# A change to a kernel

A Trainium2 kernel in raw Bass. Each change is traced through the code before it is run; then its result is given, and at the end why.

## The inputs

The reference program's inputs, by name, type and shape:

~~~text
x: float32 [256, 512]
src: int32 [8192]
dst: int32 [8192]
L0_gnn_W: float32 [512, 512]
L0_gnn_b: float32 [512]
L0_gnn_diffusion_weights: float32 [4]
L0_mix_w_qkv: float32 [1536, 512]
L0_mix_w_out: float32 [512, 512]
L0_mix_gamma: float32 [512]
L0_ffn_w_gating: float32 [512, 16]
L0_ffn_w1: float32 [16, 512, 64]
L0_ffn_w2: float32 [16, 64, 512]
L1_gnn_W1: float32 [512, 512]
L1_gnn_a_src1: float32 [8, 64]
L1_gnn_a_dst1: float32 [8, 64]
L1_gnn_b1: float32 [512]
L1_gnn_g1: float32 [512]
L1_gnn_beta1: float32 [512]
L1_gnn_W2: float32 [512, 512]
L1_gnn_a_src2: float32 [1, 512]
L1_gnn_a_dst2: float32 [1, 512]
L1_gnn_b2: float32 [512]
L1_gnn_g2: float32 [512]
L1_gnn_beta2: float32 [512]
L1_mix_W_qkv: float32 [512, 1536]
L1_mix_W_out: float32 [512, 512]
L1_mix_b_out: float32 [512]
L1_ffn_Wr: float32 [512, 8]
L1_ffn_br: float32 [8]
L1_ffn_W1: float32 [8, 512, 64]
L1_ffn_b1: float32 [8, 64]
L1_ffn_W2: float32 [8, 64, 512]
L1_ffn_b2: float32 [8, 512]
~~~

## The kernel

This version passes the check below. Parts that the changes do not touch are left out, as marked.

~~~python
import concourse.bass as bass
from concourse import mybir
from contextlib import ExitStack
def gps_two_layers(nc, A, out):
    f32, bf16, f32r = mybir.dt.float32, mybir.dt.bfloat16, mybir.dt.float32r
    i32, u32 = mybir.dt.int32, mybir.dt.uint32
    ALU, ACT, AX = mybir.AluOpType, mybir.ActivationFunctionType, mybir.AxisListType
    P = 128
    N, D = A["x"].shape
    T = N // P
    C = D // P
    EDGES = A["src"].shape[0]
    ET = EDGES // P
    H, HD = 8, 64
    STEPS = A["diffusion"].shape[0] - 1
    EXPERTS = (16, 8)
# ... lines 17 to 24 left out
    with ctx:
        def sb(name, shape, dt=f32):
            return ctx.enter_context(nc.sbuf_tensor(name, shape, dt))
        def sem(name):
            return ctx.enter_context(nc.semaphore(name))
# ... lines 30 to 41 left out
        U = len(units)
        class Weight:
# ... lines 44 to 46 left out
            def at(self, c, c0=0, c1=None):
# ... lines 48 to 50 left out
                return tuple(w[:, slot, o % UNIT:o % UNIT + n] for w in (w_hi, w_lo))
# ... lines 52 to 58 stand in the diff
        w_router = sb("w_router", [P, C, EXPERTS[1]])
        narrow_hi = sb("narrow_hi", [P, 2, C, EXPERTS[0]], f32r)
        narrow_lo = sb("narrow_lo", [P, 2, C, EXPERTS[0]], f32r)
        row_names = ["b_gnn0", "gamma0", "b1", "g1", "beta1", "b2", "g2", "beta2", "b_out1"]
        rows = sb("rows", [P, len(row_names), D])
        row = {n: rows[:, i, :] for i, n in enumerate(row_names)}
# ... lines 65 to 67 left out
        b_down1 = sb("b_down1", [EXPERTS[1], D])
        b_down_hi = sb("b_down_hi", [EXPERTS[1], D], f32r)
        b_down_lo = sb("b_down_lo", [EXPERTS[1], D], f32r)
        att1 = sb("att1", [P, 2, C])
        att2 = sb("att2", [P, 2, C])
        ident = sb("ident", [P, P])
        ones = sb("ones", [P, P])
        before = sb("before", [P, P])
# ... lines 76 to 84 left out
        xa = sb("xa", [P, T, D])
        xb = sb("xb", [P, T, D])
        xn = sb("xn", [P, T, D])
# ... lines 88 to 91 left out
        ek = sb("ek", [P, T, D])
        ekT = sb("ekT", [P, C, N])
        qT = ekT
# ... lines 95 to 105 left out
        mixed = v
        count = sb("count", [P, T, N])
        countT = sb("countT", [P, T, N])
        linked = sb("linked", [P, T, N], f32r)
        far = sb("far", [P, T, N])
        hx = sb("hx", [P, T, H, HD + 1])
        h2 = ek
        g_a = hr
        g_b = diffused
        x1g = q
# ... lines 116 to 120 left out
        rows_hi = sb("rows_hi", [EXPERTS[0], 2, N], f32r)
        rows_lo = sb("rows_lo", [EXPERTS[0], 2, N], f32r)
        alT_hi, alT_lo = rows_hi[0:H, :, :], rows_lo[0:H, :, :]
        mT_hi, mT_lo = rows_hi[0:H, 0, :], rows_lo[0:H, 0, :]
        gateT_hi, gateT_lo = rows_hi[:, 1, :], rows_lo[:, 1, :]
        mx = sb("mx", [P, T, H])
# ... lines 127 to 130 left out
        mv = sb("mv", [P, T, 2])
        veps = sb("veps", [P, T])
        rstd = sb("rstd", [P, T])
# ... lines 134 to 138 left out
        degree = sb("degree", [P, T])
# ... lines 140 to 152 left out
        bank = [ctx.enter_context(nc.psum_tensor(f"bank{i}", [P, 512], f32)) for i in range(8)]
# ... lines 154 to 160 stand in the diff
        k_full, kmax_ready, ekT_ready, ek_full, ek_ready = (sem(n) for n in
            ["k_full", "kmax_ready", "ekT_ready", "ek_full", "ek_ready"])
        q_full, q_shifted, q_exp, q_ready, qT_full, qT_ready = (sem(n) for n in
            ["q_full", "q_shifted", "q_exp", "q_ready", "qT_full", "qT_ready"])
        v_full, v_ready, ctx_full, ctx_ready = (sem(n) for n in
            ["v_full", "v_ready", "ctx_full", "ctx_ready"])
        yT_full, yT_rounded, yT_ready, o_full, mix_ready = (sem(n) for n in
            ["yT_full", "yT_rounded", "yT_ready", "o_full", "mix_ready"])
        onehot_used = sem("onehot_used")
        onehot_ready, count_full, count_ready, countT_full, linked_ready, countT_ready = (sem(n) for n in
# ... lines 171 to 175 left out
        gate_ready, gateT_full, gateT_rounded, gateT_ready, spread_full = (sem(n) for n in
            ["gate_ready", "gateT_full", "gateT_rounded", "gateT_ready", "spread_full"])
        up_full, up_ready, gated, hid_rounded, hid_ready, down_full = (sem(n) for n in
            ["up_full", "up_ready", "gated", "hid_rounded", "hid_ready", "down_full"])
        wa_full, wa_read, wa_ready, al_full, al_ready, alT_full, alT_rounded, alT_ready = (sem(n) for n in
            ["wa_full", "wa_read", "wa_ready", "al_full", "al_ready", "alT_full", "alT_rounded", "alT_ready"])
        src_full, max_ready, mT_full, mT_rounded, mT_ready, hx_full, hx_ready = (sem(n) for n in
# ... lines 183 to 192 stand in the diff
                     "out0": (o_full, 2), "up0": (up_full, 4), "down0": (down_full, 2), "gat1": (hx_full, 2),
                     "k1": (k_full, 4), "q1": (q_full, 4), "v1": (v_full, 4), "out1": (o_full, 4),
# ... lines 195 to 199 left out
        def _(sp):
            for t in range(T):
                sp.dma_start(xa[:, t, :], A["x"][t * P:(t + 1) * P, :]).then_inc(x_in, 16)
            def load(u0, u1):
                for u in range(u0, u1):
                    if u >= RAWS:
                        sp.wait_ge(lo_ready, u - RAWS + 1)
                    sp.dma_start(raw[:, u % RAWS, :], units[u][1]).then_inc(raw_in[u % RAWS], 16)
# ... lines 208 to 215 left out
            sp.dma_start(b_router[:, :], A["b_router"].partition_broadcast(P)).then_inc(small_in, 16)
            sp.dma_start(b_up1[:, :], A["b_up1"]).then_inc(small_in, 16)
            sp.dma_start(b_down1[:, :], A["b_down1"]).then_inc(small_in, 16)
            sp.dma_start(w_router[:, :, :], A["router"]).then_inc(small_in, 16)
            for a, n in enumerate(("a_src1", "a_dst1")):
                sp.dma_start(att1[:, a, :], A[n]).then_inc(small_in, 16)
            for a, n in enumerate(("a_src2", "a_dst2")):
# ... lines 223 to 233 stand in the diff
            sp.wait_ge(stored, 16 * T)
        SMALLS = 16 * (2 + len(row_names) + 8)
        @block.gpsimd
        def _(pool):
# ... lines 238 to 242 left out
            def fill(dst, base, pattern, cm):
                then(nc.gpsimd.affine_select(out=dst, in_=dst.bitcast(f32), compare_op=ALU.not_equal, fill=1.0,
                                             base=base, pattern=pattern, channel_multiplier=cm))
# ... lines 246 to 255 left out
            def split(u0, u1):
                for u in range(u0, u1):
                    pool.wait_ge(hi_ready, u + 1)
                    nc.gpsimd.tensor_tensor(w_lo[:, u % SLOTS, :], raw[:, u % RAWS, :],
                                            w_hi[:, u % SLOTS, :].bitcast(f32), ALU.subtract).then_inc(lo_ready, 1)
# ... lines 261 to 263 left out
            then(nc.gpsimd.affine_select(out=before[:, :], in_=ones[:, :], compare_op=ALU.is_gt, fill=0.0,
                                         base=0, pattern=[[1, P]], channel_multiplier=-1))
# ... lines 266 to 276 left out
            nc.gpsimd.memset(hx[:, :, :, HD:HD + 1], 1.0).then_inc(consts, 1)
            split(8, 14)
            roots(1)
            split(14, 16)
# ... lines 281 to 287 stand in the diff
            roots(6)
        @block.scalar
        def _(act):
            def copy(dst, src):
                return nc.scalar.activation(dst, src, ACT.Copy)
            def hi(u0, u1):
                for u in range(u0, u1):
                    act.wait_ge(raw_in[u % RAWS], 16 * (u // RAWS + 1))
                    if u >= SLOTS:
                        act.wait_ge(*last_read[units[u - SLOTS][0]])
                    copy(w_hi[:, u % SLOTS, :], raw[:, u % RAWS, :]).then_inc(hi_ready, 1)
            def xT_part(i, banks):
                for t in range(T):
                    act.wait_ge(xT_full, T * i + t + 1)
                    if i and t == 0:
                        act.wait_ge(*xT_read[i])
                    copy(xT_hi[:, :, t * P:(t + 1) * P], bank[banks[t]][:, :].rearrange("p (c n) -> p c n", c=C))\
                        .then_inc(xT_rounded, 1)
# ... lines 306 to 316 left out
            def mix_v(L, banks):
                for t in range(T):
                    act.wait_ge(v_full, 2 * L + t + 1)
                    if L:
                        act.wait_ge(ctx_full, 1)
                    copy(v[:, t, :], bank[banks[t]][:, :]).then_inc(v_ready, 1)
            def yT_part(L, banks):
                for j in range(2):
                    act.wait_ge(yT_full, 2 * L + j + 1)
                    if L:
                        act.wait_ge(o_full, 2)
                    copy(yT_hi[:, 2 * j:2 * j + 2, :], bank[banks[j]][:, :].rearrange("p (c n) -> p c n", c=2))\
                        .then_inc(yT_rounded, 1)
            def gate_exp(L):
                act.wait_ge(shift_ready, L + 1)
# ... lines 332 to 339 stand in the diff
                    nc.scalar.activation(cur_hi[:, (i + 1) % 2, t, :], bank[banks[t]][:, :], ACT.Copy,
                                         scale=degree[:, t:t + 1]).then_inc(cur_rounded, 1)
            def gateT_part(L, b):
                act.wait_ge(gateT_full, L + 1)
                copy(gateT_hi[0:EXPERTS[L], :], bank[b][0:EXPERTS[L], 0:N]).then_inc(gateT_rounded, 1)
# ... lines 345 to 365 left out
            for t in range(T):
                act.wait_ge(ek_full, t + 1)
                copy(ek[:, t, :], bank[4 + t][:, :]).then_inc(ek_ready, 1)
            for j in range(2):
                act.wait_ge(qT_full, j + 1)
                copy(qT[:, 2 * j:2 * j + 2, :], bank[j][:, :].rearrange("p (c n) -> p c n", c=2)).then_inc(qT_ready, 1)
            for t in range(T):
                act.wait_ge(count_full, 1)
                copy(count[:, t, :], half(2 + t, 0)).then_inc(count_ready, 1)
            act.wait_ge(countT_full, 1)
            copy(countT[:, :, :], bank[7][:, :].rearrange("p (c n) -> p c n", c=T)).then_inc(countT_ready, 1)
            yT_part(0, (4, 5))
            act.wait_ge(degree_ready, 1)
            diffuse(0, (2, 3))
            hi(14, 16)
            diffuse(1, (6, 7))
            wa_part(0)
# ... lines 383 to 389 stand in the diff
            hi(16, 18)
# ... lines 391 to 408 left out
            act.wait_ge(wa_full, 2)
            for j in range(4):
                act.wait_ge(dst_full, j + 1)
                for s in range(T):
                    for h in range(2):
# ... lines 414 to 436 stand in the diff
            xT_part(3, (0, 1))
            act.wait_ge(al_full, 2)
            copy(al[:, :, 0:2], bank[6][:, 0:2 * T].rearrange("p (t n) -> p t n", t=T)).then_inc(al_ready, 1)
            act.wait_ge(alT_full, 2)
            copy(alT_hi[0:1, :, :], bank[7][0:1, :].rearrange("p (a n) -> p a n", a=2)).then_inc(alT_rounded, 1)
            act.wait_ge(al_ready, 2)
            act.wait_ge(src_full, 5)
            for s in range(T):
                nc.scalar.activation(logit[:, s, 0, :], half(6, 0), ACT.Identity,
# ... lines 446 to 457 stand in the diff
            act.wait_ge(gexp_ready, 2)
# ... lines 459 to 465 left out
        def _(dve):
            n = [0]
            V = nc.vector
            def go(ins):
                n[0] += 1
                ins.then_inc(dve_step, 1)
                return ins
            def settle():
                dve.wait_ge(dve_step, n[0])
            def variance(i, t, src):
                go(V.bn_stats(stats[:, t, :], src))
                settle()
                go(V.bn_aggr(mv[:, t, :], stats[:, t, :]))
                settle()
                if i:
                    dve.wait_ge(rstd_ready, T * (i - 1) + t + 1)
                V.tensor_scalar(veps[:, t:t + 1], mv[:, t, 1:2], EPS, None, ALU.add).then_inc(var_ready, 1)
            def norm_rows(i, dst, src, t, s=None):
                dve.wait_ge(rstd_ready, T * i + t + 1)
                ins = V.tensor_scalar(dst, src, mv[:, t, 0:1], rstd[:, t:t + 1], ALU.subtract, ALU.mult)
                return ins.then_inc(s, 1) if s else go(ins)
            def xT_part(i, banks):
                for t in range(T):
                    dve.wait_ge(xT_rounded, T * i + t + 1)
                    cols = slice(t * P, (t + 1) * P)
                    V.tensor_tensor(xT_lo[:, :, cols], bank[banks[t]][:, :].rearrange("p (c n) -> p c n", c=C),
                                    xT_hi[:, :, cols].bitcast(f32), ALU.subtract).then_inc(xT_ready, 1)
            def yT_part(L, banks):
                for j in range(2):
                    dve.wait_ge(yT_rounded, 2 * L + j + 1)
                    V.tensor_tensor(yT_lo[:, 2 * j:2 * j + 2, :],
                                    bank[banks[j]][:, :].rearrange("p (c n) -> p c n", c=2),
                                    yT_hi[:, 2 * j:2 * j + 2, :].bitcast(f32), ALU.subtract).then_inc(yT_ready, 1)
            def small_split(hi, lo, src):
                go(V.tensor_copy(hi, src))
                settle()
                V.tensor_tensor(lo, src, hi.bitcast(f32), ALU.subtract).then_inc(narrow_ready, 1)
# ... lines 503 to 509 left out
            def q_shift(L, banks):
                for t in range(T):
                    dve.wait_ge(q_full, 2 * L + t + 1)
                    src = bank[banks[t]][:, :].rearrange("p (h n) -> p h n", h=H)
                    go(V.tensor_reduce(qmax[:, t, :], src, AX.X, ALU.max))
                    settle()
                    V.tensor_tensor(q[:, t, :].rearrange("p (h n) -> p h n", h=H), src,
                                    bc(qmax[:, t, :], [P, H, HD]), ALU.subtract).then_inc(q_shifted, 1)
# ... lines 518 to 667 left out
            for t in range(T):
                norm_rows(0, xn[:, t, :], xa[:, t, :], t, xn_ready)
# ... lines 670 to 675 stand in the diff
            def onehots(j0, j1):
                for j in range(j0, j1):
                    if j >= RING:
                        dve.wait_ge(onehot_used, j - RING + 1)
                    for a in range(2):
# ... lines 681 to 702 stand in the diff
                    .then_inc(cur_ready, 1)
# ... lines 704 to 725 stand in the diff
            STEPB = ((2, 3), (6, 7), (2, 3))
            def diffuse(i):
# ... lines 728 to 735 left out
                for t in range(T):
                    src = bank[STEPB[i][t]][:, :]
                    dve.wait_ge(step_full, T * i + t + 1)
# ... lines 739 to 744 stand in the diff
                    go(V.tensor_tensor(sl, sl, ident[:, :], ALU.add))
            settle()
            go(V.tensor_scalar(far[:, :, :], count[:, :, :], 0.0, -FAR, ALU.is_equal, ALU.mult))
            for t in range(T):
                dve.wait_ge(o_full, t + 1)
# ... lines 750 to 793 left out
            for j in range(4):
# ... lines 795 to 805 left out
                ins.then_inc(max_ready, 1)
            dve.wait_ge(max_ready, 4)
            dve.wait_ge(al_ready, 1)
            go(V.tensor_tensor(mx[:, :, :], mx[:, :, :], al[:, :, H:2 * H], ALU.add))
            settle()
# ... lines 811 to 887 stand in the diff
                                          op0=ALU.add, op1=ALU.max, accum_out=mx[:, t, 0:1]))
# ... lines 889 to 892 left out
            V.scalar_tensor_tensor(mz[:, :, 0:1], mx[:, :, 0:1], SLOPE, mx[:, :, 0:1], ALU.mult, ALU.max)\
                .then_inc(max_ready, 1)
# ... lines 895 to 898 left out
            dve.wait_ge(mT_rounded, 2)
            V.tensor_tensor(mT_lo[0:1, :], bank[5][0:1, 0:N], mT_hi[0:1, :].bitcast(f32), ALU.subtract)\
                .then_inc(mT_ready, 1)
            dve.wait_ge(max_full, 5)
            for s in range(T):
                V.tensor_tensor(logit[:, s, 0, :], logit[:, s, 0, :], half(7, 0), ALU.subtract).then_inc(shifted, 1)
            for s in range(T):
# ... lines 906 to 922 stand in the diff
            xT_part(4, (3, 4))
# ... lines 924 to 926 left out
            for t in range(T):
                dve.wait_ge(down_full, 2 + t + 1)
                V.tensor_tensor(xa[:, t, :], bank[3 + t][:, :], xb[:, t, :], ALU.add).then_inc(out_ready, 1)
        @block.tensor
        def _(pe):
            mm = nc.tensor.matmul
            def product(dst, lhs, rhs, k):
                for c in range(k):
                    ins = mm(dst, lhs(c), rhs(c), start=c == 0, stop=c == k - 1)
                return ins
            def split_product(dst, lhs, rhs, k, waits=None):
                for c in range(k):
                    (l_hi, l_lo), (r_hi, r_lo) = lhs(c), rhs(c)
                    mm(dst, l_hi, r_hi, start=c == 0, stop=False)
                    mm(dst, l_hi, r_lo, start=False, stop=False)
                    ins = mm(dst, l_lo, r_hi, start=False, stop=c == k - 1)
                return ins
            def xT_at(c, t=None):
                cols = slice(0, N) if t is None else slice(t * P, (t + 1) * P)
                return xT_hi[:, c, cols], xT_lo[:, c, cols]
            def weights_in(w):
                pe.wait_ge(lo_ready, w.first + w.units)
            def xT_made(i, src, banks, after=()):
                for t in range(T):
                    pe.wait_ge(xn_ready, T * i + t + 1)
                    for s, nn in after:
                        pe.wait_ge(s, nn)
                    for c in range(C):
# ... lines 955 to 967 stand in the diff
                weights_in(w)
                for m in range(C):
                    ins = split_product(half(4 + m // 2, m % 2), lambda c: w.at(c, m * P, (m + 1) * P), xT_at, C)
                    if m % 2:
                        ins.then_inc(full, 1)
            def ek_made(L, banks):
                for t in range(T):
                    for m in range(C):
                        ins = nc.tensor.transpose(bank[banks[t]][:, m * P:(m + 1) * P], ekT[:, m, t * P:(t + 1) * P],
                                                  ident[:, :])
                    ins.then_inc(ek_full, 1)
            def qT_made(banks):
                for j in range(2):
# ... lines 981 to 985 left out
                    ins.then_inc(qT_full, 1)
            def context(b):
                for m in range(C):
# ... lines 989 to 999 stand in the diff
            def attn_out(name, banks):
                w = Weight(name)
# ... lines 1002 to 1009 left out
            def positions(L, b):
                E2 = 2 * EXPERTS[L]
                E = EXPERTS[L]
# ... lines 1013 to 1015 left out
                mm(bank[b][:, E2:2 * E2], before[:, :], mask[:, 1, 0:E2], start=False, stop=True)
# ... lines 1017 to 1031 stand in the diff
                    if m % 2:
                        ins.then_inc(spread_full, 1)
            def up(name, m0, m1):
                w = Weight(name)
                weights_in(w)
                for m in range(m0, m1):
                    ins = split_product(half(m // 2, m % 2), lambda c: w.at(c, m * P, (m + 1) * P), xT_at, C)
                    if m % 2:
                        ins.then_inc(up_full, 1)
# ... lines 1041 to 1053 left out
            def logits(b, L, i):
                E = EXPERTS[L]
                for t in range(T):
                    pe.wait_ge(xT_ready, T * i + t + 1)
                    ins = split_product(bank[b][:, t * E:(t + 1) * E], lambda c: xT_at(c, t),
# ... lines 1059 to 1065 stand in the diff
                                  (lambda m: att2[:, :, m]) if g else (lambda m: attblk[:, m, :]), C)
                ins.then_inc(wa_full, 1)
# ... lines 1068 to 1094 left out
            pe.wait_ge(ek_ready, 2)
            context(6)
# ... lines 1097 to 1103 stand in the diff
                    ins = nc.tensor.transpose(bank[7][:, s * N + t * P:s * N + (t + 1) * P],
                                              count[:, t, s * P:(s + 1) * P], ident[:, :])
            ins.then_inc(countT_full, 1)
            def diffuse(i, banks):
                for t in range(T):
                    for s in range(T):
                        adj = linked[:, s, t * P:(t + 1) * P]
# ... lines 1111 to 1117 stand in the diff
            attn_out("out0", (0, 1))
# ... lines 1119 to 1125 left out
            attention_weights(1)
# ... lines 1127 to 1140 stand in the diff
            pe.wait_ge(wa_ready, 2)
# ... lines 1142 to 1149 left out
            def node_rows(g, b):
                hh = 1 if g else H
                pe.wait_ge(al_ready, g + 1)
                for a in range(2):
                    for t in range(T):
                        ins = nc.tensor.transpose(bank[b][0:hh, a * N + t * P:a * N + (t + 1) * P],
                                                  al[:, t, a * hh:(a + 1) * hh], ident[:, :])
                ins.then_inc(alT_full, 1)
# ... lines 1158 to 1175 stand in the diff
            pe.wait_ge(ekT_ready, 8)
# ... lines 1177 to 1205 stand in the diff
            node_terms(1, 6, 3)
            node_rows(1, 7)
            pe.wait_ge(alT_ready, 2)
            for a in range(2):
# ... lines 1210 to 1220 stand in the diff
            pe.wait_ge(weight_ready, 10)
            for t in range(T):
                product(bank[t][:, :], lambda s: logit[:, s, 0, t * P:(t + 1) * P], lambda s: h2[:, s, :], T)
# ... lines 1224 to 1234 stand in the diff
                g_hi, g_lo = gateT_hi[0:EXPERTS[1], cols], gateT_lo[0:EXPERTS[1], cols]
# ... lines 1236 to 1284 left out
~~~

## The check

Each version is built for the chip and then run in the instruction-level simulator with its race detector on. The run must end, and the outputs must be finite and agree with the reference within bounds. A version can fail by a data race, a semaphore race, a deadlock, NaN or inf, wrong values, a read of memory that it has not written, or a refusal by the build. The simulator fills memory that was never written with NaN and refuses most reads of bytes that still belong to an earlier tile.

## Change 1, to the kernel above

~~~diff
--- before.py
+++ after.py
@@ -52,7 +52,8 @@
         ring = sb("ring", [P, 4 * 1024])
         RING = 16
         onehot = ring[:, :].bitcast(bf16).rearrange("p (j a n) -> p j a n", j=RING, a=2)
-        wt = ring[:, 2048:4096].rearrange("p (c n) -> p c n", c=C)
+        w1t = ring[:, 2048:4096].rearrange("p (c n) -> p c n", c=C)
+        w2t = ring[:, 0:2048].rearrange("p (c n) -> p c n", c=C)
         hid = ring[:, 0:2048].rearrange("p (c n) -> p c n", c=8)
         logit = ring[:, :].rearrange("p (s h n) -> p s h n", s=T, h=H)
         w_gate = sb("w_gate", [P, C, EXPERTS[0]])
@@ -154,7 +155,7 @@
         x_in, edges_in, small_in = sem("x_in"), sem("edges_in"), sem("small_in")
         raw_in = [sem(f"raw_in{i}") for i in range(RAWS)]
         hi_ready, lo_ready = sem("hi_ready"), sem("lo_ready")
-        gate_in, wt_in, narrow_ready = sem("gate_in"), sem("wt_in"), sem("narrow_ready")
+        w1t_in, w2t_in, narrow_ready = sem("w1t_in"), sem("w2t_in"), sem("narrow_ready")
         consts, iota_ready = sem("consts"), sem("iota_ready")
         var_ready, rstd_ready, xn_ready = sem("var_ready"), sem("rstd_ready"), sem("xn_ready")
         xT_full, xT_rounded, xT_ready = sem("xT_full"), sem("xT_rounded"), sem("xT_ready")
@@ -183,10 +184,10 @@
             ["src_full", "max_ready", "mT_full", "mT_rounded", "mT_ready", "hx_full", "hx_ready"])
         dst_full, z_ready, max_full, shifted, exp_ready, weight_ready = (sem(n) for n in
             ["dst_full", "z_ready", "max_full", "shifted", "exp_ready", "weight_ready"])
-        agg_full, elu_min, elu_exp, out_ready, stored = (sem(n) for n in
-            ["agg_full", "elu_min", "elu_exp", "out_ready", "stored"])
+        agg_full, y_ready, elu_exp, out_ready, stored = (sem(n) for n in
+            ["agg_full", "y_ready", "elu_exp", "out_ready", "stored"])
         degree_ready = sem("degree_ready")
-        attblk_ready, agg_ready = sem("attblk_ready"), sem("agg_ready")
+        agg_ready, xn_less_one = sem("agg_ready"), sem("xn_less_one")
         dve_step, pool_step = sem("dve_step"), sem("pool_step")
         xT_read = {1: (h_full, 2), 2: (up_full, 4), 3: (v_full, 4), 4: (hx_full, 4)}
         last_read = {"k0": (k_full, 2), "q0": (q_full, 2), "v0": (v_full, 2), "gnn0": (h_full, 2),
@@ -223,11 +224,9 @@
                 sp.dma_start(att2[:, a, :], A[n]).then_inc(small_in, 16)
             load(8, 14)
             sp.wait_ge(count_full, 1)
-            sp.dma_start(wt, A["w1t"]).then_inc(wt_in, 16)
-            load(14, 16)
-            sp.wait_ge(wa_full, 1)
-            sp.dma_start(wt, A["w2t"]).then_inc(wt_in, 16)
-            load(16, U)
+            sp.dma_start(w1t, A["w1t"]).then_inc(w1t_in, 16)
+            sp.dma_start(w2t, A["w2t"]).then_inc(w2t_in, 16)
+            load(14, U)
             for t in range(T):
                 sp.wait_ge(out_ready, t + 1)
                 sp.dma_start(out[t * P:(t + 1) * P, :], xa[:, t, :]).then_inc(stored, 16)
@@ -281,7 +280,10 @@
             roots(2)
             split(16, 20)
             roots(3)
-            split(20, 32)
+            split(20, 26)
+            pool.wait_ge(xT_full, 6)
+            nc.gpsimd.tensor_scalar(xn[:, :, :], xn[:, :, :], -1.0, None, ALU.add).then_inc(xn_less_one, 1)
+            split(26, 32)
             roots(4)
             split(32, 34)
             roots(5)
@@ -332,8 +334,9 @@
                 nc.scalar.activation(prob[:, :, 0:EXPERTS[L]], lg[:, :, 0:EXPERTS[L]], ACT.Exp)\
                     .then_inc(gexp_ready, 1)
             def elu(g):
-                act.wait_ge(elu_min, g + 1)
-                nc.scalar.activation(g_b[:, :, :], g_b[:, :, :], ACT.Exp).then_inc(elu_exp, 1)
+                for t in range(T):
+                    act.wait_ge(y_ready, T * g + t + 1)
+                    nc.scalar.activation(g_b[:, t, :], g_a[:, t, :], ACT.Exp).then_inc(elu_exp, 1)
             def diffuse(i, banks):
                 for t in range(T):
                     act.wait_ge(step_full, T * i + t + 1)
@@ -383,7 +386,7 @@
             wa_part(1)
             xT_part(1, (4, 5))
             gate_exp(0)
-            act.wait_ge(wa_full, 1)
+            act.wait_ge(wa_full, 2)
             for m in range(8):
                 act.wait_ge(up_full, m // 2 + 1)
                 nc.scalar.activation(hid[:, m, :], half(m // 2, m % 2), ACT.Relu).then_inc(up_ready, 1)
@@ -414,23 +417,26 @@
                         hh = 2 * j + h
                         nc.scalar.activation(logit[:, s, hh, :], half(PAIR[j], h), ACT.Identity,
                                              bias=al[:, s, hh:hh + 1]).then_inc(z_ready, 1)
-            act.wait_ge(mT_full, 1)
-            copy(mT_hi[:, :], bank[4][0:H, 0:N]).then_inc(mT_rounded, 1)
+                if j == 1:
+                    act.wait_ge(mT_full, 1)
+                    copy(mT_hi[:, :], bank[4][0:H, 0:N]).then_inc(mT_rounded, 1)
             mix_q(1)
-            hi(28, 30)
-            mix_v(1, (2, 3))
-            hi(30, 32)
+            mix_v(1, (5, 4))
             for t in range(T):
                 act.wait_ge(ek_full, 2 + t + 1)
-                copy(ek[:, t, :], bank[4 + t][:, :]).then_inc(ek_ready, 1)
+                copy(ek[:, t, :], bank[2 + t][:, :]).then_inc(ek_ready, 1)
             for j in range(4):
                 for s in range(T):
                     act.wait_ge(shifted, 2 * j + s + 1)
                     nc.scalar.activation(logit[:, s, 2 * j:2 * j + 2, :], logit[:, s, 2 * j:2 * j + 2, :],
                                          ACT.Exp).then_inc(exp_ready, 1)
-            for j in range(2):
-                act.wait_ge(qT_full, 2 + j + 1)
-                copy(qT[:, 2 * j:2 * j + 2, :], bank[2 + j][:, :].rearrange("p (c n) -> p c n", c=2)).then_inc(qT_ready, 1)
+                if j == 1:
+                    hi(28, 30)
+                    for i in range(2):
+                        act.wait_ge(qT_full, 2 + i + 1)
+                        copy(qT[:, 2 * i:2 * i + 2, :], bank[4 + i][:, :].rearrange("p (c n) -> p c n", c=2))\
+                            .then_inc(qT_ready, 1)
+            hi(30, 32)
             yT_part(1, (5, 2))
             elu(0)
             hi(32, 34)
@@ -446,12 +452,12 @@
                                      bias=al[:, s, 0:1]).then_inc(z_ready, 1)
             act.wait_ge(mT_full, 2)
             copy(mT_hi[0:1, :], bank[5][0:1, 0:N]).then_inc(mT_rounded, 1)
+            for t in range(T):
+                act.wait_ge(hx_full, 2 + t + 1)
+                copy(h2[:, t, :], bank[3 + t][:, :]).then_inc(hx_ready, 1)
             for s in range(T):
                 act.wait_ge(shifted, 8 + s + 1)
                 nc.scalar.activation(logit[:, s, 0, :], logit[:, s, 0, :], ACT.Exp).then_inc(exp_ready, 1)
-            for t in range(T):
-                act.wait_ge(hx_full, 2 + t + 1)
-                copy(h2[:, t, :], bank[3 + t][:, :]).then_inc(hx_ready, 1)
             elu(1)
             xT_part(4, (3, 4))
             gate_exp(1)
@@ -670,6 +676,7 @@
             dve.wait_ge(iota_ready, 1)
             go(V.tensor_copy(iota_bf[:, :], iota_i[:, :]))
             go(V.tensor_copy(iota_f[:, :], iota_i[:, 0:E0]))
+            xT_part(0, (0, 1))
             dve.wait_ge(edges_in, 32)
             go(V.tensor_copy(edges[:, :, :], edges_i[:, :, :]))
             settle()
@@ -681,22 +688,17 @@
                         ins = V.tensor_scalar(onehot[:, j % RING, a, :], iota_bf[:, :], edges[:, a, j:j + 1], None,
                                               ALU.is_equal)
                     ins.then_inc(onehot_ready, 1)
-            onehots(0, 4)
-            xT_part(0, (0, 1))
-            onehots(4, 16)
+            onehots(0, 16)
             k_max(0)
             onehots(16, 32)
             q_shift(0, (0, 1))
             onehots(32, 48)
             q_norm(0)
             dve.wait_ge(small_in, SMALLS)
-            small_split(narrow_hi[:, 0, :, :], narrow_lo[:, 0, :, :], w_gate[:, :, :])
-            small_split(narrow_hi[:, 1, :, 0:EXPERTS[1]], narrow_lo[:, 1, :, 0:EXPERTS[1]], w_router[:, :, :])
-            small_split(b_down_hi[:, :], b_down_lo[:, :], b_down1[:, :])
-            onehots(48, 64)
             for t in range(T):
                 dve.wait_ge(h_full, t + 1)
                 V.tensor_tensor(hr[:, t, :], bank[t][:, :], row["b_gnn0"], ALU.add).then_inc(hr_ready, 1)
+            onehots(48, 64)
             for t in range(T):
                 dve.wait_ge(cur_rounded, t + 1)
                 V.tensor_tensor(cur_lo[:, 0, t, :], hr[:, t, :], cur_hi[:, 0, t, :].bitcast(f32), ALU.subtract)\
@@ -704,22 +706,24 @@
                 go(V.tensor_scalar(diffused[:, t, :], hr[:, t, :], diffusion[:, 0:1], None, ALU.mult))
             context(0, 6)
             dve.wait_ge(count_ready, 2)
+            go(V.tensor_scalar(far[:, :, :], count[:, :, :], 1.0, None, ALU.min))
+            settle()
+            dve.wait_ge(countT_full, 1)
+            go(V.scalar_tensor_tensor(linked[:, :, :], bank[7][:, :].rearrange("p (c n) -> p c n", c=T), 1.0,
+                                      far[:, :, :], ALU.min, ALU.max))
+            settle()
+            for t in range(T):
+                sl = linked[:, t, t * P:(t + 1) * P]
+                V.tensor_tensor(sl, sl.bitcast(f32), ident[:, :], ALU.add).then_inc(linked_ready, 1)
+            dve.wait_ge(linked_ready, 2)
             dve.wait_ge(countT_ready, 1)
-            go(V.tensor_tensor(far[:, :, :], count[:, :, :], countT[:, :, :], ALU.add))
-            settle()
-            go(V.tensor_scalar(far[:, :, :], far[:, :, :], 1.0, None, ALU.min))
-            settle()
-            for t in range(T):
-                sl = far[:, t, t * P:(t + 1) * P]
-                go(V.tensor_tensor(sl, sl, ident[:, :], ALU.add))
-            settle()
-            V.tensor_copy(linked[:, :, :], far[:, :, :]).then_inc(linked_ready, 1)
-            go(V.tensor_reduce(degree[:, :], far[:, :, :], AX.X, ALU.add))
+            go(V.tensor_reduce(degree[:, :], linked[:, :, :].bitcast(f32), AX.X, ALU.add))
             settle()
             go(V.tensor_scalar(degree[:, :], degree[:, :], 1.0, None, ALU.max))
             settle()
             V.reciprocal(degree[:, :], degree[:, :]).then_inc(degree_ready, 1)
             dve.wait_ge(degree_ready, 1)
+            small_split(narrow_hi[:, 0, :, :], narrow_lo[:, 0, :, :], w_gate[:, :, :])
             for i in range(STEPS):
                 go(V.tensor_scalar(degree_w[:, i, :], degree[:, :], diffusion[:, i + 1:i + 2], None, ALU.mult))
             yT_part(0, (4, 5))
@@ -739,6 +743,8 @@
                     V.scalar_tensor_tensor(diffused[:, t, :], src, degree_w[:, i, t:t + 1], diffused[:, t, :],
                                            ALU.mult, ALU.add).then_inc(step_read, 1)
             diffuse(0)
+            small_split(narrow_hi[:, 1, :, 0:EXPERTS[1]], narrow_lo[:, 1, :, 0:EXPERTS[1]], w_router[:, :, :])
+            small_split(b_down_hi[:, :], b_down_lo[:, :], b_down1[:, :])
             for t in range(T):
                 for m in (count, countT):
                     sl = m[:, t, t * P:(t + 1) * P]
@@ -811,77 +817,86 @@
             V.scalar_tensor_tensor(mz[:, :, :], mx[:, :, :], SLOPE, mx[:, :, :], ALU.mult, ALU.max)\
                 .then_inc(max_ready, 1)
             k_max(1)
-            dve.wait_ge(mT_rounded, 1)
-            V.tensor_tensor(mT_lo[:, :], bank[4][0:H, 0:N], mT_hi[:, :].bitcast(f32), ALU.subtract)\
-                .then_inc(mT_ready, 1)
-            for j in range(4):
+            def leaky(j):
                 dve.wait_ge(z_ready, 4 * j + 4)
                 for s in range(T):
                     z = logit[:, s, 2 * j:2 * j + 2, :]
                     go(V.scalar_tensor_tensor(z, z, SLOPE, z, ALU.mult, ALU.max))
-            settle()
-            q_shift(1, (2, 3))
-            for j in range(4):
+            def less_max(j):
                 dve.wait_ge(max_full, j + 1)
                 for s in range(T):
                     z = logit[:, s, 2 * j:2 * j + 2, :]
                     V.tensor_tensor(z, z, bank[PAIR[j]][:, :].rearrange("p (h n) -> p h n", h=2), ALU.subtract)\
                         .then_inc(shifted, 1)
-            q_norm(1)
-            for j in range(4):
+            def edge_weights(j):
                 for s in range(T):
                     dve.wait_ge(exp_ready, 2 * j + s + 1)
                     z = logit[:, s, 2 * j:2 * j + 2, :]
                     V.scalar_tensor_tensor(z, z, BIG, countT[:, s:s + 1, :].broadcast_to([P, 2, N]), ALU.min, ALU.mult)\
                         .then_inc(weight_ready, 1)
-            context(1, 4)
-            def gat_norm(g, i):
-                b, gg, beta = (("b1", "g1", "beta1"), ("b2", "g2", "beta2"))[g]
-                settle()
-                for t in range(T):
-                    go(V.tensor_tensor(g_a[:, t, :], g_a[:, t, :], row[b], ALU.add))
-                settle()
-                for t in range(T):
-                    variance(i, t, g_a[:, t, :])
-                for t in range(T):
-                    norm_rows(i, g_a[:, t, :], g_a[:, t, :], t)
-                settle()
-                for t in range(T):
-                    go(V.tensor_tensor(g_a[:, t, :], g_a[:, t, :], row[gg], ALU.mult))
-                settle()
-                for t in range(T):
-                    go(V.tensor_tensor(g_a[:, t, :], g_a[:, t, :], row[beta], ALU.add))
-                settle()
-                V.tensor_scalar(g_b[:, :, :], g_a[:, :, :], 0.0, None, ALU.min).then_inc(elu_min, 1)
-                dve.wait_ge(elu_exp, g + 1)
-                go(V.scalar_tensor_tensor(g_a[:, :, :], g_a[:, :, :], 0.0, g_b[:, :, :], ALU.max, ALU.add))
-                settle()
-            AGG = ((0, 1), (6, 7))
-            for t in range(T):
-                for u in range(2):
-                    dve.wait_ge(agg_full, 2 * t + u + 1)
+            leaky(0)
+            leaky(1)
+            dve.wait_ge(mT_rounded, 1)
+            V.tensor_tensor(mT_lo[:, :], bank[4][0:H, 0:N], mT_hi[:, :].bitcast(f32), ALU.subtract)\
+                .then_inc(mT_ready, 1)
+            q_shift(1, (2, 3))
+            leaky(2)
+            leaky(3)
+            settle()
+            less_max(0)
+            less_max(1)
+            q_norm(1)
+            edge_weights(0)
+            edge_weights(1)
+            less_max(2)
+            less_max(3)
+            context(1, 3)
+            edge_weights(2)
+            edge_weights(3)
+            yT_part(1, (5, 2))
+            def gat_norm(g, i, t):
+                gg, beta = (("g1", "beta1"), ("g2", "beta2"))[g]
+                y = g_a[:, t, :]
+                settle()
+                variance(i, t, y)
+                go(V.scalar_tensor_tensor(y, y, mv[:, t, 0:1], row[gg], ALU.subtract, ALU.mult))
+                settle()
+                dve.wait_ge(rstd_ready, T * i + t + 1)
+                V.scalar_tensor_tensor(y, y, rstd[:, t:t + 1], row[beta], ALU.mult, ALU.add).then_inc(y_ready, 1)
+            def elu(g, t, dst, base, s=None):
+                y = g_a[:, t, :]
+                dve.wait_ge(y_ready, T * g + t + 1)
+                go(V.scalar_tensor_tensor(base, y, 0.0, base, ALU.max, ALU.add))
+                settle()
+                dve.wait_ge(elu_exp, T * g + t + 1)
+                ins = V.scalar_tensor_tensor(dst, g_b[:, t, :], 1.0, base, ALU.min, ALU.add)
+                return ins.then_inc(s, 1) if s else go(ins)
+            AGG = ((0, 6), (1, 7))
+            for u in range(2):
+                for t in range(T):
+                    dve.wait_ge(agg_full, 2 * u + t + 1)
                     src = bank[AGG[t][u]][:, 0:4 * (HD + 1)].rearrange("p (h n) -> p h n", h=4)
                     go(V.reciprocal(mx[:, t, 4 * u:4 * u + 4], src[:, :, HD]))
                     settle()
                     dst = g_a[:, t, 4 * u * HD:4 * (u + 1) * HD].rearrange("p (h n) -> p h n", h=4)
                     V.tensor_tensor(dst, src[:, :, 0:HD], bc(mx[:, t, 4 * u:4 * u + 4], [P, 4, HD]), ALU.mult)\
                         .then_inc(agg_ready, 1)
-            dve.wait_ge(agg_ready, 4)
-            yT_part(1, (5, 2))
-            gat_norm(0, 4)
+                    dve.wait_ge(agg_ready, 2 * u + t + 1)
+                    row_b1 = row["b1"][:, 4 * u * HD:4 * (u + 1) * HD].rearrange("p (h n) -> p h n", h=4)
+                    go(V.tensor_tensor(dst, dst, row_b1, ALU.add))
+            for t in range(T):
+                gat_norm(0, 4, t)
             dve.wait_ge(qT_full, 4)
-            for t in range(T):
-                V.scalar_tensor_tensor(x1g[:, t, :], g_a[:, t, :], -1.0, xn[:, t, :], ALU.add, ALU.add)\
-                    .then_inc(xn_ready, 1)
+            dve.wait_ge(xn_less_one, 1)
+            for t in range(T):
+                elu(0, t, x1g[:, t, :], xn[:, t, :], xn_ready)
+            for t in range(T):
+                dve.wait_ge(o_full, 2 + t + 1)
+                V.tensor_tensor(mixed[:, t, :], bank[3 + t][:, :], row["b_out1"], ALU.add).then_inc(mix_ready, 1)
             xT_part(3, (0, 1))
             dve.wait_ge(alT_rounded, 2)
             V.tensor_tensor(alT_lo[0:1, :, :], bank[7][0:1, :].rearrange("p (a n) -> p a n", a=2),
                             alT_hi[0:1, :, :].bitcast(f32), ALU.subtract).then_inc(alT_ready, 1)
-            for t in range(T):
-                dve.wait_ge(o_full, 2 + t + 1)
-                V.tensor_tensor(mixed[:, t, :], bank[3 + t][:, :], row["b_out1"], ALU.add).then_inc(mix_ready, 1)
-            dve.wait_ge(mix_ready, 4)
-            go(V.tensor_tensor(mixed[:, :, :], mixed[:, :, :], xa[:, :, :], ALU.add))
             dve.wait_ge(src_full, 5)
             for t in range(T):
                 go(V.tensor_tensor_reduce(out=junk[:, t, :], in0=half(2, 0), in1=far[:, t, :], scale=1.0, scalar=-BIG,
@@ -906,17 +921,20 @@
                 dve.wait_ge(exp_ready, 8 + s + 1)
                 V.scalar_tensor_tensor(logit[:, s, 0, :], logit[:, s, 0, :], BIG, countT[:, s, :], ALU.min, ALU.mult)\
                     .then_inc(weight_ready, 1)
+            dve.wait_ge(mix_ready, 4)
+            go(V.tensor_tensor(mixed[:, :, :], mixed[:, :, :], xa[:, :, :], ALU.add))
+            settle()
+            go(V.scalar_tensor_tensor(mixed[:, :, :], x1g[:, :, :], -1.0, mixed[:, :, :], ALU.add, ALU.add))
             for t in range(T):
                 dve.wait_ge(agg_full, 4 + t + 1)
                 go(V.reciprocal(mx[:, t, 1:2], bank[(2, 5)[t]][:, 0:1]))
                 settle()
-                go(V.tensor_scalar(g_a[:, t, :], bank[t][:, :], mx[:, t, 1:2], None, ALU.mult))
-            gat_norm(1, 5)
-            go(V.scalar_tensor_tensor(g_a[:, :, :], g_a[:, :, :], -1.0, x1g[:, :, :], ALU.add, ALU.add))
-            settle()
-            go(V.tensor_tensor(xb[:, :, :], g_a[:, :, :], mixed[:, :, :], ALU.add))
-            settle()
-            for t in range(T):
+                go(V.scalar_tensor_tensor(g_a[:, t, :], bank[t][:, :], mx[:, t, 1:2], row["b2"], ALU.mult, ALU.add))
+            for t in range(T):
+                gat_norm(1, 5, t)
+            for t in range(T):
+                elu(1, t, xb[:, t, :], mixed[:, t, :])
+                settle()
                 variance(6, t, xb[:, t, :])
             for t in range(T):
                 norm_rows(6, xn[:, t, :], xb[:, t, :], t, xn_ready)
@@ -955,13 +973,13 @@
                         ins = nc.tensor.transpose(bank[banks[t]][:, c * P:(c + 1) * P], src[:, t, c * P:(c + 1) * P],
                                                   ident[:, :])
                     ins.then_inc(xT_full, 1)
-            def rows_of(name, banks, full, i, waits=()):
+            def rows_of(name, banks, full, i, read=lambda t: None):
                 w = Weight(name)
                 weights_in(w)
-                for s, nn in waits:
-                    pe.wait_ge(s, nn)
                 for t in range(T):
                     pe.wait_ge(xT_ready, T * i + t + 1)
+                    if read(t):
+                        pe.wait_ge(*read(t))
                     split_product(bank[banks[t]][:, :], lambda c: xT_at(c, t), w.at, C).then_inc(full, 1)
             def k_of(name, full):
                 w = Weight(name)
@@ -989,11 +1007,8 @@
                     cols = slice(m * P, (m + 1) * P)
                     ins = product(bank[b][:, cols], lambda t: ek[:, t, cols], lambda t: v[:, t, cols], T)
                 ins.then_inc(ctx_full, 1)
-            def yT_made(L, banks, waits):
+            def yT_made(L, banks):
                 for m in range(C):
-                    if m % 2 == 0:
-                        for s, nn in waits[m // 2]:
-                            pe.wait_ge(s, nn)
                     ins = mm(half(banks[m // 2], m % 2), ctxbd[:, m, :], qT[:, m, :], start=True, stop=True)
                     if m % 2:
                         ins.then_inc(yT_full, 1)
@@ -1017,15 +1032,15 @@
                 mm(bank[b][:, 2 * E2:2 * E2 + E], ones[:, :], mask[:, 0, 0:E], start=True, stop=False)
                 mm(bank[b][:, 2 * E2:2 * E2 + E], ones[:, :], mask[:, 1, 0:E], start=False, stop=True)\
                     .then_inc(pos_full, 1)
-            def gate_spread(L, b, banks, waits):
+            def gate_rows(L, b):
                 E = EXPERTS[L]
                 pe.wait_ge(gate_ready, L + 1)
                 for t in range(T):
                     ins = nc.tensor.transpose(bank[b][0:E, t * P:(t + 1) * P], gate[:, t, 0:E], ident[:, :])
                 ins.then_inc(gateT_full, 1)
+            def gate_spread(L, banks):
+                E = EXPERTS[L]
                 pe.wait_ge(gateT_ready, L + 1)
-                for s, nn in waits:
-                    pe.wait_ge(s, nn)
                 for m in range(len(banks) * 2):
                     ins = selected(half(banks[m // 2], m % 2), spread[0:E, m, :, :].rearrange("p a f -> p (a f)"),
                                    gateT_hi[0:E, :], gateT_lo[0:E, :])
@@ -1059,7 +1074,8 @@
                                         lambda c: (narrow_hi[:, L, c, 0:E], narrow_lo[:, L, c, 0:E]), C)
                 ins.then_inc(logits_full, 1)
             def attention_weights(g):
-                pe.wait_ge(wt_in, 16 * (g + 1))
+                wt = w2t if g else w1t
+                pe.wait_ge(w2t_in if g else w1t_in, 16)
                 for kc in range(C):
                     o = kc * A2 + (2 * H if g else 0)
                     ins = product(bank[4 + g][:, o:o + (2 if g else 2 * H)], lambda m: wt[:, m, kc * P:(kc + 1) * P],
@@ -1097,7 +1113,7 @@
             counts(48, 64).then_inc(count_full, 1)
             pe.wait_ge(ctx_ready, 2)
             pe.wait_ge(qT_ready, 2)
-            yT_made(0, (4, 5), ((), ()))
+            yT_made(0, (4, 5))
             pe.wait_ge(count_ready, 2)
             for s in range(T):
                 for t in range(T):
@@ -1111,7 +1127,7 @@
                         mm(bank[banks[t]][:, :], adj, cur_hi[:, i % 2, s, :], start=s == 0, stop=False)
                         ins = mm(bank[banks[t]][:, :], adj, cur_lo[:, i % 2, s, :], start=False, stop=s == T - 1)
                     ins.then_inc(step_full, 1)
-            pe.wait_ge(linked_ready, 1)
+            pe.wait_ge(linked_ready, 2)
             pe.wait_ge(cur_ready, 2)
             diffuse(0, (2, 3))
             pe.wait_ge(yT_ready, 2)
@@ -1127,14 +1143,16 @@
             pe.wait_ge(wa_read, 2)
             xT_made(1, xn, (4, 5))
             pe.wait_ge(step_read, 4)
-            pe.wait_ge(narrow_ready, 3)
+            pe.wait_ge(narrow_ready, 1)
             logits(6, 0, 1)
             pe.wait_ge(mix_ready, 2)
             pe.wait_ge(step_read, 6)
-            up("up0", 0, 6)
+            up("up0", 0, 5)
             positions(0, 7)
-            up("up0", 6, 8)
-            gate_spread(0, 6, (4, 5, 7, 6), ())
+            up("up0", 5, 7)
+            gate_rows(0, 6)
+            up("up0", 7, 8)
+            gate_spread(0, (4, 5, 7, 6))
             for t in range(T):
                 down("down0", t, bank[t][:, :], 8, 0, False)
             xT_made(2, xn, (2, 3))
@@ -1158,18 +1176,19 @@
             node_terms(0, 4, 2)
             node_rows(0, 5)
             PAIR = (0, 1, 6, 7)
-            def broadcast(rows_hi, rows_lo, full):
+            def broadcast(rows_hi, rows_lo, full, read):
                 for h in range(H):
+                    if read and h % 2 == 0:
+                        pe.wait_ge(*read(h // 2))
                     ins = selected(half(PAIR[h // 2], h % 2), pick[:, h, :], rows_hi, rows_lo)
                     if h % 2:
                         ins.then_inc(full, 1)
             pe.wait_ge(alT_ready, 1)
             pe.wait_ge(xn_ready, 6)
-            broadcast(alT_hi[:, 0, :], alT_lo[:, 0, :], src_full)
+            broadcast(alT_hi[:, 0, :], alT_lo[:, 0, :], src_full, None)
             rows_of("gat1", (2, 3), hx_full, 2)
             k_of("k1", k_full)
-            pe.wait_ge(max_ready, 4)
-            broadcast(alT_hi[:, 1, :], alT_lo[:, 1, :], dst_full)
+            broadcast(alT_hi[:, 1, :], alT_lo[:, 1, :], dst_full, lambda j: (max_ready, j + 1))
             pe.wait_ge(hx_ready, 2)
             rows_of("q1", (2, 3), q_full, 2)
             pe.wait_ge(max_ready, 5)
@@ -1177,29 +1196,29 @@
             for t in range(T):
                 ins = nc.tensor.transpose(bank[4][0:H, t * P:(t + 1) * P], mz[:, t, :], ident[:, :])
             ins.then_inc(mT_full, 1)
+            rows_of("v1", (5, 4), v_full, 2, lambda t: (mT_ready, 1) if t else None)
+            broadcast(mT_hi[:, :], mT_lo[:, :], max_full, lambda j: (z_ready, 4 * j + 4))
             pe.wait_ge(q_shifted, 4)
-            rows_of("v1", (2, 3), v_full, 2)
-            pe.wait_ge(mT_ready, 1)
-            pe.wait_ge(z_ready, 16)
-            broadcast(mT_hi[:, :], mT_lo[:, :], max_full)
-            ek_made(1, (4, 5))
+            ek_made(1, (2, 3))
             pe.wait_ge(q_ready, 4)
             pe.wait_ge(v_ready, 4)
-            qT_made((2, 3))
+            qT_made((4, 5))
             pe.wait_ge(ek_ready, 4)
-            context(4)
-            pe.wait_ge(weight_ready, 8)
-            AGG = ((0, 1), (6, 7))
-            for t in range(T):
-                for h in range(H):
-                    o = (h % 4) * (HD + 1)
-                    ins = product(bank[AGG[t][h // 4]][:, o:o + HD + 1],
-                                  lambda s: logit[:, s, h, t * P:(t + 1) * P], lambda s: hx[:, s, h, :], T)
-                    if h % 4 == 3:
-                        ins.then_inc(agg_full, 1)
+            context(3)
+            AGG = ((0, 6), (1, 7))
+            def aggregate(u):
+                pe.wait_ge(weight_ready, 4 * u + 4)
+                for t in range(T):
+                    for h in range(4 * u, 4 * u + 4):
+                        o = (h % 4) * (HD + 1)
+                        ins = product(bank[AGG[t][u]][:, o:o + HD + 1],
+                                      lambda s: logit[:, s, h, t * P:(t + 1) * P], lambda s: hx[:, s, h, :], T)
+                    ins.then_inc(agg_full, 1)
+            aggregate(0)
             pe.wait_ge(ctx_ready, 4)
             pe.wait_ge(qT_ready, 4)
-            yT_made(1, (5, 2), ((), ()))
+            yT_made(1, (5, 2))
+            aggregate(1)
             pe.wait_ge(yT_ready, 4)
             attn_out("out1", (3, 4))
             xT_made(3, x1g, (0, 1))
@@ -1210,11 +1229,14 @@
                 ins = selected(half((2, 6)[a], 0), pick[0:1, 0, :], alT_hi[0:1, a, :], alT_lo[0:1, a, :])
             ins.then_inc(src_full, 1)
             pe.wait_ge(mix_ready, 4)
-            rows_of("gat2", (3, 4), hx_full, 3)
+            w = Weight("gat2")
+            weights_in(w)
+            split_product(bank[3][:, :], lambda c: xT_at(c, 0), w.at, C).then_inc(hx_full, 1)
             pe.wait_ge(max_ready, 6)
             for t in range(T):
                 ins = nc.tensor.transpose(bank[5][0:1, t * P:(t + 1) * P], mz[:, t, 0:1], ident[:, :])
             ins.then_inc(mT_full, 1)
+            split_product(bank[4][:, :], lambda c: xT_at(c, 1), w.at, C).then_inc(hx_full, 1)
             pe.wait_ge(mT_ready, 2)
             selected(half(7, 0), pick[0:1, 0, :], mT_hi[0:1, :], mT_lo[0:1, :]).then_inc(max_full, 1)
             pe.wait_ge(hx_ready, 4)
@@ -1224,11 +1246,13 @@
                 product(bank[(2, 5)[t]][:, 0:1], lambda s: logit[:, s, 0, t * P:(t + 1) * P],
                         lambda s: ones[:, 0:1], T).then_inc(agg_full, 1)
             xT_made(4, xn, (3, 4))
+            pe.wait_ge(narrow_ready, 3)
             logits(5, 1, 4)
-            up("up1", 0, 2)
+            up("up1", 0, 3)
             positions(1, 6)
-            up("up1", 2, C)
-            gate_spread(1, 7, (2, 5), ())
+            up("up1", 3, C)
+            gate_rows(1, 7)
+            gate_spread(1, (2, 5))
             for t in range(T):
                 dst = bank[3 + t][:, :]
                 cols = slice(t * P, (t + 1) * P)
~~~

### Trace

1. Hunks, in order, with T=2, C=4, N=256.
- `wt` becomes `w1t` (ring 2048:4096) and `w2t` (ring 0:2048, the bytes of `hid`).
- Semaphores: new `w1t_in`, `w2t_in`, `y_ready`, `xn_less_one`; `gate_in`, `wt_in`, `elu_min`, `attblk_ready` removed.
- SP: both loads follow `count_full` 1.
- Pool: `xn -= 1` after `xT_full` 6.
- ACT: `elu` per tile; `hid` waits `wa_full` 2; the mT copy moves to j==1; v from banks (5,4), ek from 2/3, qT from 4/5; the `h2` copy moves earlier.
- DVE: `xT_part(0)` and the `small_split` calls move; `linked` is built from bank 7 directly; `leaky`/`less_max`/`edge_weights` interleave; new `gat_norm`, `elu`; AGG = ((0,6),(1,7)); the `mixed` work moves.
- PE: per-tile and per-pair waits; `gate_rows` split off; `linked_ready` 2; `narrow_ready` 1, later 3; new banks for layer 1; `aggregate(u)`; gat2 split in two; `up` ranges shift.

2. Ring. Does `w2t` collide with `onehot` or `hid`? Both DMAs follow `sp.wait_ge(count_full, 1)`, raised by the last counts matmul, and the Trainium skill, "TensorE: Matmul & The Clock Gate", states that matmuls end in program order. `hid` is written after `act.wait_ge(wa_full, 2)`, raised at the end of `attention_weights(1)`, the reader of `w2t`. Each DMA has its own semaphore with target 16. Closed. Any use of the removed names would be in lines left out.

3. Bank 7 at `countT`. PE writes the transposes of `count` into bank 7, then `ins.then_inc(countT_full, 1)`.
- ACT: `act.wait_ge(countT_full, 1)`, then `copy(countT[:, :, :], bank[7][:, :]...)`, raising `countT_ready`.
- DVE, new: `dve.wait_ge(countT_full, 1)`, then `scalar_tensor_tensor(linked, bank[7][:, :]..., 1.0, far, min, max)`.

Is either read ordered behind the other? The DVE waits before its read are `count_ready` 2, a `settle()` and `countT_full` 1. `count_ready` 2 comes from the ACT copies that precede the bank 7 copy, so it says nothing of that copy. `dve.wait_ge(countT_ready, 1)` stands after the read, after `linked_ready` 2. ACT has no wait on a DVE semaphore between `count_ready` and its copy. Both engines are released by the same increment and read all 512 columns on all 128 partitions. The Trainium skill, "PSUM — Partial Sum Buffer", states that two engines on one bank and quadrant at once raise the collision error, a ScalarE read against a VectorE read included, and that colliding readers get wrong data. Before the change DVE touched only the SBUF copy, after `countT_ready`. This is an unordered PSUM bank conflict, present on every schedule.

4. `linked` values and legality. For non-negative counts, max(min(a,1), min(b,1)) equals min(a+b,1). The instruction has one PSUM tensor input, which is allowed. Two diagonal adds raise `linked_ready` to 2, matching the PE wait and the DVE wait before the `degree` reduce. The values 0, 1, 2 are the same as before.

5. `narrow_ready`. The `w_gate` split gives 1, awaited before `logits(6, 0, 1)`. The router and `b_down` splits give 2 and 3, awaited before `logits(5, 1, 4)`. All three follow `small_in`. The counts agree.

6. `xn_less_one`. `xT_full` 6 ends `xT_made(2, xn, ...)`, which itself waited on `xn_ready` 5 and 6. The Pool write thus follows the DVE write and the PE read. DVE waits `xn_less_one` 1 before `elu(0, ...)`. The operands are SBUF only, legal for Pool. Other readers of `xn` in that span would be in lines left out.

7. Banks 4 and 5 in layer 1. PE passes `ekT_ready` 8, then transposes `mz` into bank 4. ACT copies at j==1, DVE subtracts after `mT_rounded` 1 and raises `mT_ready` 1. v1: t=0 goes to bank 5 with no extra wait, its k contents read by `ekT_ready` 8; t=1 goes to bank 4 after `mT_ready` 1. `qT_made((4, 5))` follows `v_ready` 4. Is there a cycle at j==1? `mT_full` 1 needs `max_ready` 5 and `ekT_ready` 8. The old ACT code waited `mT_full` directly after this loop, and the loop body raises only `z_ready`, which PE awaits later. No cycle forms.

8. PAIR banks (0,1,6,7). The dst broadcast of pair j waits `max_ready` j+1; the max broadcast waits `z_ready` 4, 8, 12, 16, each covering the four ACT reads of that bank. `less_max(j)` waits `max_full` j+1, after the `settle()` behind the `leaky` calls. `shifted` rises 1..4, then 5..8; `weight_ready` likewise. `aggregate(0)` writes banks 0 and 1 after `weight_ready` 4, which chains back through `exp_ready` 4 to `shifted` 4. `aggregate(1)` writes 6 and 7 after 8. `agg_full` 1..4 maps to (u,t) = (0,0), (0,1), (1,0), (1,1) on both sides.

9. Banks 2 and 3. `ek_made(1, (2, 3))` follows `q_shifted` 4; `context(3)` follows `ek_ready` 4; DVE reads `context(1, 3)`. `yT_made(1, (5, 2))` follows `qT_ready` 4 and `ek_ready` 4. `attn_out("out1", (3, 4))` follows `ctx_ready` 4. ACT's wait on `qT_full` at j==1 needs `q_ready` 4, and `q_norm(1)` precedes `edge_weights(0)`, so progress holds. `xT_made(3, x1g, (0, 1))` waits `xn_ready` 7, raised after the wait on `agg_ready` 4.

10. ELU. max(y,0) + min(exp y, 1) − 1 equals ELU. The −1 sits in `xn` for g=0 and in `mixed` for g=1. `y_ready` and `elu_exp` run 1, 2, then 3, 4 on both engines. `mv` is read after the `settle()` inside `variance`. The last `mixed` update is settled before `gat_norm(1, 5, 0)`. The bias b1 is added per half, b2 within the fused multiply. The arithmetic is preserved.

11. Tail. Both gat2 products follow `mix_ready` 4; `hx_full` 3 and 4 match banks 3 and 4. `up("up1", 0, 3)` reaches bank 1 after `xn_ready` 10, behind the DVE aggregate reads. `gate_rows` keeps the `gate_ready` wait and `gate_spread` the `gateT_ready` wait; the removed wait lists were empty.

12. Weighing. The semaphore counts, the bank moves of layer 1 and the arithmetic close on printed lines. The one open fault is step 3: ACT and DVE read bank 7 with only `countT_full` 1 in front of each. It lies in layer 0, earlier than the other rearranged work, and the missing order does not depend on timing. The forecast is a race report as a PSUM bank conflict on bank 7; a pass remains possible only if the two reads go unflagged.

Verdict before the run: it fails with a data race (chance of passing: 30 in 100).

### Result

The version failed with a data race.

~~~text
PsumBankConflict: PSUM bank conflict (core 0): Activation READ(bank7) and the earlier DVE READ(bank7) both use PSUM bank 7, partitions 0-31, and nothing orders them: the earlier instruction is DVE instruction #166 and engine Activation is only synchronized with DVE instructions through #164.
Prior Instruction I-873 : DVE TensorScalarPtr wait:S[countT_full]>=1 out=[dt.float32r@linked_set:[[512, 128], [1, 512]]] in=[dt.float32@bank7_set:[[512, 128], [1, 512]], 1, dt.float32@far_set:[[512, 128], [1, 512]]] op0=AluOpType.min reverse0=False op1=AluOpType.max reverse1=False apply_transpose=False is_tensor_scalar_addr=False is_scalar_tensor_tensor=True is_tensor_tensor_scan=False negate_second_output=False  update:S[dve_step]++1
Current Instruction I-364 : ACT Activation wait:S[countT_full]>=1 out=[dt.float32@countT_set:[[512, 128], [1, 512]]] in=[dt.float32@bank7_set:[[512, 128], [1, 512]], 0, 1, 0] func=ActivationFunctionType.Copy  update:S[countT_ready]++1
~~~

## Trying a fix

Step 3 found this fault. The report pairs DVE #166 (I-873), the `scalar_tensor_tensor` that writes `linked`, with ACT I-364, the `countT` copy. Activation is synchronized with DVE only through #164. Moving DVE's wait for `countT_ready` ahead of its bank 7 read supplies the missing order.

~~~diff
--- before.py
+++ after.py
@@ -709,5 +709,5 @@
             go(V.tensor_scalar(far[:, :, :], count[:, :, :], 1.0, None, ALU.min))
             settle()
-            dve.wait_ge(countT_full, 1)
+            dve.wait_ge(countT_ready, 1)
             go(V.scalar_tensor_tensor(linked[:, :, :], bank[7][:, :].rearrange("p (c n) -> p c n", c=T), 1.0,
                                       far[:, :, :], ALU.min, ALU.max))
~~~

The copy on ACT raises `countT_ready` on completion, so the DVE read of bank 7 follows it. The copy needs no DVE result later than its own, and the kernel before the change waited for the same count at this place, so no cycle arises. The later identical wait is harmless. `linked_ready` 2 now also covers the ACT read before PE reuses bank 7. The risk left is a hidden fault in the rearranged layer 1, where left-out lines limit the tracing. Chance of passing: 77 in 100.

The patched version passed the check.

The run confirms that with DVE's bank 7 read behind `countT_ready` 1 the check passes, no second fault appearing; the patched version was not run on a chip. The patch cures the fault. It gives up starting `linked` before ACT's copy is done, but keeps the direct PSUM read; holding ACT's copy behind that read would also order the pair. The later `countT_ready` wait is now redundant. Hunks that no run tested alone are not proven.

## Why change 1 failed

The rule is stated in the Trainium skill, "PSUM — Partial Sum Buffer", and the message agrees: two engines may not use one bank and quadrant at once, reads against reads included. Before the change DVE read only the SBUF copy, behind `dve.wait_ge(countT_ready, 1)`. On a chip, overlapping reads raise `PSUM_COLLISION` and can return wrong data, which here feeds `linked` and `countT`.

The trace in hindsight. Step 3 decided it and holds. One clause of step 12 is false on the order of the work: the bank 7 read is not earlier than all other rearranged work, since the moved `xT_part(0, (0, 1))`, the regrouped `onehots` calls and the `hr` loop stand before it on DVE.

The result settles step 12's doubt: the checker does flag a read against a read. The patched version keeps everything steps 2 and 5 to 11 examined, and the `linked` arithmetic of step 4, and no second fault was reported.

Left-out lines carried parts of steps 2 and 6 (flagged there), step 7 (the source of `ekT_ready` 8), step 8 (the DVE bank reads behind `max_ready` 1 to 4) and step 9 (`q_norm`, DVE's `context`). The clause of step 12 that the counts and bank moves "close on printed lines" is therefore also false.

To carry over. When a change lets an engine read a PSUM bank directly in place of an SBUF copy, list every engine that touches the same quadrants of that bank and check that semaphores order each pair of accesses by different engines. Two readers on different engines released by the same producer increment can still collide where nothing else orders them.
